# A change to a kernel

A Trainium2 kernel in raw Bass. Each change is traced through the code before it is run; then its result is given, and at the end why.

## The inputs

The reference program's inputs, by name, type and shape:

~~~text
L0_attn_x: float32 [8, 1024, 256]
L0_attn_Wq: float32 [256, 256]
L0_attn_Wk: float32 [256, 256]
L0_attn_Wv: float32 [256, 256]
L0_attn_Wo: float32 [256, 256]
L0_ffn_q_node_w: float32 [15, 256]
L0_ffn_q_node_b: float32 [15]
L0_ffn_q_w1: float32 [16, 256, 64]
L0_ffn_q_b1: float32 [16, 64]
L0_ffn_q_w2: float32 [16, 64, 256]
L0_ffn_q_b2: float32 [16, 256]
L0_ffn_k_node_w: float32 [15, 256]
L0_ffn_k_node_b: float32 [15]
L0_ffn_k_w1: float32 [16, 256, 64]
L0_ffn_k_b1: float32 [16, 64]
L0_ffn_k_w2: float32 [16, 64, 256]
L0_ffn_k_b2: float32 [16, 256]
L0_ffn_v_node_w: float32 [15, 256]
L0_ffn_v_node_b: float32 [15]
L0_ffn_v_w1: float32 [16, 256, 64]
L0_ffn_v_b1: float32 [16, 64]
L0_ffn_v_w2: float32 [16, 64, 256]
L0_ffn_v_b2: float32 [16, 256]
~~~

## The kernel

This version passes the check below. Parts that the changes do not touch are left out, as marked.

~~~python
from contextlib import ExitStack
import concourse.bass as bass
from concourse import mybir
from concourse.alu_op_type import AluOpType as ALU
ACT = mybir.ActivationFunctionType
F32 = mybir.dt.float32
F32R = mybir.dt.float32r
BF16 = mybir.dt.bfloat16
P = 128
LN_EPS = 1e-5
B, S, C = 8, 1024, 256
HEADS, DH = 16, 16
WIN = 64
HALO = WIN // 2
QT = S // P
NBLK = S // WIN
GH = 8
DV = DH + 1
# ... lines 19 to 22 left out
SPLIT_ROWS = 6 * DH
ROWS = SPLIT_ROWS + 3
NETS = 3
LEAVES, LEAF_W = 16, 64
# ... lines 27 to 29 left out
TILE = 256
# ... lines 31 to 40 left out
PAGE_MORE = 10
SETUP = 2
TRANSFERS = 20
# ... lines 44 to 58 stand in the diff
LAST_TREE, LAST_PLACE, LAST_SCATTER, EARLY_SCATTERS = 0, 7, 25, 6
MAX_AT = (18, 34, 50, 66)
# ... lines 61 to 71 stand in the diff
NODES_AT = (42, 58, 74, 90)
# ... lines 73 to 79 stand in the diff
        "T": 1 <= u < 2 * B,
        "q": 0 <= u + 1 < 2 * B, "k": 0 <= u + 1 < 2 * B, "d": 0 <= u + 1 < 2 * B,
        "X": b + 1 < B,
        "V": 0 <= b < B, "S": 0 <= b < B,
# ... lines 84 to 87 left out
def names_at(b, g):
    if (b, g) in LAST_JOBS:
        return LAST_JOBS[b, g][0]
    return JOBS[g] if b < B else []
# ... lines 92 to 95 left out
def before(kinds, b, g, j):
    n = 0
    for bb in range(-1, B + 2):
        for gg in (0, 1):
            for jj, name in enumerate(names_at(bb, gg)):
                if (bb, gg, jj) >= (b, g, j):
                    return n
                if name[0] in kinds and present(name, bb, gg):
                    n += 1
    return n
ALL_JOBS = "TqkXVSORK"
SPLIT_JOBS = "TqkXR"
def wait(eng, sem, value):
    if isinstance(value, int) and value <= 0:
        return
    eng.wait_ge(sem, value)
def alone(eng):
    eng.nop(nofuse=True)
# ... lines 114 to 119 left out
class Shared:
    def __init__(self, nc, ctx):
        def sb(name, shape, dt=F32):
            return ctx.enter_context(nc.sbuf_tensor(name, shape, dt))
        self.xs = [nc.dram_tensor(f"sorted_x{n}", (IN_ROWS, C), F32).ap() for n in range(NETS)]
        self.ident = sb("ident", [P, P])
# ... lines 126 to 133 left out
    def place_weights(self, slot0):
        def at(name, offset, shape, dt=F32):
# ... lines 136 to 139 left out
    def weight_transfer(self, eng, net, s, k, done):
        _, _, a1, c1, a2, c2 = net
        if k < 2:
            dst = self.w1[s][:, :, 2 + k, :].bitcast(F32)
            src = a1[:, P * k:P * k + P, :].rearrange("l p h -> p l h")
        elif k < 4:
            r = 32 * (k - 2)
            dst, src = self.w1[s][r:r + 1, :, 4, :].bitcast(F32), c1.unsqueeze(0)
        elif k < 12:
            half, ls = (k - 4) // 4, slice(4 * (k % 4), 4 * (k % 4) + 4)
            dst = self.w2[s][64 * half:64 * half + 64, 1, ls].bitcast(F32)
            src = a2[ls].rearrange("l h c -> h l c")
        else:
            ls = slice(2 * (k - 12), 2 * (k - 12) + 2)
            dst = self.b2[s][:, C * ls.start:C * ls.stop]
# ... lines 155 to 160 left out
def window_attention(nc, x, w_q, w_k, w_v, w_o, nets, x1, keep):
    with ExitStack() as ctx:
        def sb(name, shape, dt=F32):
            return ctx.enter_context(nc.sbuf_tensor(name, shape, dt))
        def psum(name, shape):
            return ctx.enter_context(nc.psum_tensor(name, shape, F32))
        def sem(name):
            return ctx.enter_context(nc.semaphore(name))
        ident, neg_half, y = keep.ident, keep.neg_half, keep.y
# ... lines 170 to 183 left out
        neg_one = sb("neg_one", [P, 1])
        ident_b = sb("ident_b", [P, P], BF16)
        outside = sb("outside", [P, WIN], BF16)
        pads = sb("pads", [P, 2], BF16)
        x_in = sb("x_in", [P, QT, C])
        xt_hi = sb("xt_hi", [P, 2, XPAD], F32R)
        xt_lo = sb("xt_lo", [P, 2, XPAD], F32R)
        k_diff = d_parts[:, 2:4, :].rearrange("p a s -> p (a s)").bitcast(F32)
        rest = sb("rest", [P, S // 2])
        row_max = [sb(f"row_max{g}", [P, STEPS]) for g in (0, 1)]
# ... lines 194 to 205 stand in the diff
        rt_hi = sb("rt_hi", [P, 2, 2 * P], F32R)
        rt_lo = sb("rt_lo", [P, 2, 2 * P], F32R)
        node_raw = above[0:NETS * NODE_PAD, 3, 0:C]
# ... lines 209 to 238 left out
        earlier = sb("earlier", [P, P], BF16)
# ... lines 240 to 243 left out
        rstd = sb("rstd", [P, QT])
        p_diff = [psum(f"p_diff{i}", [P, 512]) for i in range(2)]
# ... lines 246 to 251 stand in the diff
        p_job = psum("p_job", [P, 512])
        s_w = sem("weights_loaded")
        s_const = sem("constants_step")
        s_whi = sem("weights_hi")
        s_wlo = sem("weights_lo")
# ... lines 257 to 260 left out
        s_jdone = sem("job_results_out_of_the_bank")
# ... lines 262 to 274 left out
        s_stack = [sem(f"stack_loaded{h}") for h in range(GH)]
# ... lines 276 to 281 left out
        s_e1 = sem("first_exp")
        s_ww = sem("window_weights")
# ... lines 284 to 291 stand in the diff
        s_veps = sem("var_eps_ready")
        s_rstd = sem("rstd_ready")
# ... lines 294 to 393 left out
        def late(b, g, step, lag):
            for age in (1, 0):
                w = 2 * b + g - age
                for h in range(GH):
                    if 0 <= w < 2 * B and QT * h + lag == step + STEPS * age:
                        yield w, w % 2, h
# ... lines 400 to 406 left out
        def _(sp):
# ... lines 408 to 446 left out
            def clear(i, n, r):
                wait_alone(sp, s_nz, 6)
                rows = xs[n][TILE * i:TILE * i + TILE, :].rearrange("(p j) c -> p (j c)", p=P)
# ... lines 450 to 455 left out
            def load_stack(b, g, h):
# ... lines 457 to 462 left out
                rows = slice(h, P, GH)
                half = SPLIT_ROWS // 2
# ... lines 465 to 479 left out
        def _(pool):
            n = 0
            def const(ins):
                nonlocal n
                n += 1
                ins.then_inc(s_const, 1)
            const(nc.gpsimd.memset(ident[:], 0.0))
            const(nc.gpsimd.memset(outside[:], 0.0))
            pool.wait_ge(s_const, 2)
# ... lines 489 to 492 left out
            pool.wait_ge(s_const, 4)
# ... lines 494 to 499 left out
            pool.wait_ge(s_const, 9)
            const(nc.gpsimd.memset(k_stack[SPLIT_ROWS:ROWS, :, HALO:HALO + S], 1.0))
            pool.wait_ge(s_const, 10)
            const(nc.gpsimd.memset(v_tiles[:, :, :, DH:DV], 1.0))
            pool.wait_ge(s_const, 11)
            const(nc.gpsimd.memset(v_tiles[0:HALO, 0, :, DH:DV], 0.0))
            pool.wait_ge(s_const, 12)
            const(nc.gpsimd.memset(v_tiles[HALO:64, VT - 1, :, DH:DV], 0.0))
            pool.wait_ge(s_const, 13)
            const(nc.gpsimd.memset(pads[:], 0.0))
            pool.wait_ge(s_const, 14)
            const(nc.gpsimd.memset(pads[0:HALO, 0:1], OUTSIDE))
            const(nc.gpsimd.memset(pads[P - HALO:P, 1:2], OUTSIDE))
# ... lines 513 to 518 stand in the diff
            pool.wait_ge(s_const, CONSTANTS)
            nc.gpsimd.memset(node_raw, 0.0).then_inc(s_nz, 1)
            nc.gpsimd.memset(node_b[:], 0.0).then_inc(s_nz, 1)
# ... lines 522 to 527 left out
            def table(i):
                if i < LEAVES:
                    nc.gpsimd.memset(leaf_id[:, :, i:i + 1], float(i)).then_inc(s_leaf_id, 1)
            def unit(b, g):
                u = 2 * b + g
                for s in range(STEPS):
# ... lines 534 to 547 left out
                    for j, kind, i in jobs(b, g, s, 3):
                        if kind in PROJ:
# ... lines 550 to 553 left out
                            if kind == "d":
                                pool.wait_ge(s_drest, before("d", b, g, j) + 1)
                            else:
                                pool.wait_ge(s_jdone, before(ALL_JOBS, b, g, j) + 1)
                            alone(pool)
                            nc.gpsimd.tensor_copy(parts[:, 2, cols], rest[:]).then_inc(s_mid, 1)
                            pool.wait_ge(s_mid, k + 1)
                            nc.gpsimd.tensor_tensor(parts[:, low, cols], rest[:], parts[:, 2, cols],
# ... lines 562 to 581 stand in the diff
                    if r < last:
                        pool.wait_ge(s_jdone, before(ALL_JOBS, r + 2, 0, names_at(r + 2, 0).index("K0")) + 1)
                    else:
                        pool.wait_ge(s_jdone, jobs_done + 11)
# ... lines 586 to 592 left out
                if k == 1:
                    nc.gpsimd.tensor_scalar(over[:], over[:], 1.0 / TILE, 0.5 - 0.5 / TILE,
                                            ALU.mult, ALU.add).then_inc(s_page, 1)
                if k == 2:
                    nc.gpsimd.tensor_scalar(over[:], over[:], 0.0, whole, ALU.max, ALU.add).then_inc(s_page, 1)
                if k == 3:
                    nc.gpsimd.tensor_scalar(pages, wide[0], -whole, None, ALU.add).then_inc(s_page, 1)
                if 4 <= k < 8:
                    by, of, to = 1 << (k - 4), (0, 1, 2, 1)[k - 4], (1, 2, 1, 2)[k - 4]
                    nc.gpsimd.tensor_tensor(sums[:, to, :, AHEAD - 1:AHEAD - 1 + LEAVES],
                                            sums[:, of, :, AHEAD - 1:AHEAD - 1 + LEAVES],
                                            sums[:, of, :, AHEAD - 1 - by:AHEAD - 1 - by + LEAVES],
                                            ALU.add).then_inc(s_page, 1)
                if k == 8:
                    nc.gpsimd.tensor_scalar(wide[1], first, float(TILE), None, ALU.mult).then_inc(s_page, 1)
                if k == 9:
                    nc.gpsimd.tensor_tensor(more[:], fresh[:], start, ALU.subtract).then_inc(s_page, 1)
                if k == 10:
                    nc.gpsimd.tensor_tensor(sums[:, 0, :, AHEAD - 1], first[:, :, LEAVES - 1], pages[:, :, LEAVES - 1],
                                            ALU.add).then_inc(s_page, 1)
# ... lines 613 to 616 left out
                if k == 13:
                    nc.gpsimd.tensor_tensor(base, base, step_a[:], ALU.add).then_inc(s_page, 1)
                if k == 14:
                    nc.gpsimd.tensor_scalar(wide[2], pages, float(TILE), None, ALU.mult).then_inc(s_page, 1)
                if k == 15:
                    nc.gpsimd.tensor_tensor(cap, cap, step_a[:], ALU.add).then_inc(s_page, 1)
                if k == 16:
                    nc.gpsimd.tensor_tensor(count, count, got[:], ALU.add).then_inc(s_page, 1)
                if k == 17:
                    nc.gpsimd.tensor_tensor(room, cap, count, ALU.subtract).then_inc(s_page, 1)
                if k == 18:
                    nc.gpsimd.tensor_tensor(into, count, base, ALU.add).then_inc(s_page, 1)
                if k == 19:
                    nc.gpsimd.tensor_tensor(start, cap, base, ALU.add).then_inc(s_page, 1)
            def max_rows(w, i, k):
# ... lines 632 to 639 left out
                wait(pool, s_win, GH * (w - 1) + 2 * i + 2)
                alone(pool)
                for part in range(3):
                    row = SPLIT_ROWS + part
                    pool.dma_start(q_stack[row:row + 1, 2 * i:2 * i + 2, :],
                                   m_parts[:, part, :]).then_inc(s_mrow, 16)
            def values(b, g):
                pool.wait_ge(s_jdone, before(ALL_JOBS, b, 0, JOBS[0].index("V4")) + 1)
                wait(pool, s_pv, GH * (2 * b + g - 1))
                alone(pool)
                hs = slice(GH * g, GH * g + GH)
# ... lines 651 to 667 stand in the diff
                nc.gpsimd.tensor_scalar(var_eps[:], mean_var[:, :, 1], LN_EPS, None, ALU.add).then_inc(s_veps, 1)
                pool.wait_ge(s_veps, b + 1)
                nc.gpsimd.tensor_tensor(rstd[:], var_eps[:], neg_half[:], ALU.pow).then_inc(s_rstd, 1)
            def last_spread(h):
                qs = slice(QT // 2 * h, QT // 2 * h + QT // 2)
                pool.wait_ge(s_mv, QT * last + QT // 2 * (h + 1))
                alone(pool)
                nc.gpsimd.tensor_scalar(var_eps[:, qs], mean_var[:, qs, 1], LN_EPS, None, ALU.add).then_inc(s_veps, 1)
# ... lines 676 to 695 left out
        def _(pe):
            pe.wait_ge(s_const, 3)
# ... lines 698 to 701 left out
            def rank(part):
# ... lines 703 to 706 left out
                for t in range(4 * part, 4 * part + 4):
                    ins = nc.tensor.matmul(ranks[:, t + 1:QT + 1], all_ones[:],
                                           blocks[:, t:t + 1].to_broadcast([P, QT - t, NCOL]),
                                           start=False, stop=t == QT - 1, skip_group_check=True)
                return ins
            def job(b, g, j, kind, i, part):
                u = 2 * b + g
                if part == 0:
                    wait(pe, s_jdone, before(ALL_JOBS, b, g, j))
# ... lines 716 to 722 stand in the diff
                        pe.wait_ge(s_norm, QT * (b - 2 + g) + 2 * i + 2)
                    if kind == "K":
                        pe.wait_ge(s_tree, 1 + TREE * (b - 1))
                if kind == "T":
                    for q in (2 * part, 2 * part + 1):
                        ins = nc.tensor.transpose(p_job[:, P * q:P * q + P], att[:, 4 * i + q, :], ident[:])
# ... lines 729 to 734 left out
                if kind == "X":
                    c, half = i // 2, i % 2
# ... lines 737 to 764 left out
            def unit(b, g):
                cur = 0 <= b < B
                u = 2 * b + g
                if g == 1 and b == -1:
                    pe.wait_ge(s_wlo, 4)
                    pe.wait_ge(s_whi, 4)
                    pe.wait_ge(s_const, CONSTANTS)
# ... lines 772 to 779 left out
                for s in range(STEPS):
# ... lines 781 to 793 left out
                    for part in (0, 1, 2):
                        for j, kind, i in jobs(b, g, s, part):
                            if kind != "d" and (part < 2 or kind == "S"):
                                job(b, g, j, kind, i, part)
# ... lines 798 to 808 stand in the diff
                wait(pe, s_go, k)
                if r == B - 2:
                    four_node_scores(i, p_win).then_inc(s_rn, 1)
                    return
                for t in (0, 1):
                    cols = slice(P * t, P * t + P)
# ... lines 815 to 818 left out
            def four_node_scores(p, bank):
                for t in range(4):
                    cols = slice(HALO + P * (4 * p + t), HALO + P * (4 * p + t) + P)
                    for c in (0, 1):
                        ins = three(bank[:, NCOL * t:NCOL * t + NCOL], xt_hi[:, c, cols], xt_lo[:, c, cols],
                                    node_hi[:, c, :], node_lo[:, c, :], c == 0, c == 1)
# ... lines 825 to 831 stand in the diff
                    ins.then_inc(s_jmm, 1)
                pe.wait_ge(s_above, 2 * B * STEPS)
                pe.wait_ge(s_jdone, before(ALL_JOBS, B, 1, 0))
                for i in range(4):
                    pe.wait_ge(s_jdone, jobs_done + i // 2 + 1)
# ... lines 837 to 842 left out
                pe.wait_ge(s_e1, 2 * 2 * B * GH)
                pe.wait_ge(s_go, decisions_of(last - 1))
                for p in (0, 1):
# ... lines 846 to 853 left out
                    pe.wait_ge(s_jdone, jobs_done + 2 * p + 8)
                    four_node_scores(p, bank_n[p]).then_inc(s_rn, 1)
                pe.wait_ge(s_jdone, jobs_done + 6)
# ... lines 857 to 880 left out
            def window_scores(w, o, h, half):
# ... lines 882 to 884 left out
                wait(pe, s_e1, 2 * k + half)
# ... lines 886 to 892 left out
                nc.tensor.matmul(p_win[:, edge], ident_b[:], pads[:, half:half + 1].to_broadcast([P, WIN]),
                                 start=False, stop=False, skip_group_check=True)
                for n in range(NBLK // 2):
                    i = NBLK // 2 * half + n
                    ins = nc.tensor.matmul(p_win[:, WIN * n:WIN * n + WIN], k_stack[0:ROWS, h, WIN * i:WIN * i + P],
                                           q_stack[0:ROWS, h, WIN * i:WIN * i + WIN], start=False,
                                           stop=n == NBLK // 2 - 1, skip_group_check=True)
                if half == 1:
# ... lines 901 to 925 stand in the diff
            for n in range(NETS):
                ins = nc.tensor.transpose(p_job[0:1, TAB * n:TAB * n + TAB], page_leaf[0:TAB, n:n + 1],
                                          ident[0:TAB, 0:TAB])
            ins.then_inc(s_lt, 1)
        @block.scalar
        def _(act):
# ... lines 932 to 936 left out
            def job(b, g, j, kind, i):
                u = 2 * b + g
                if kind == "d":
                    act.wait_ge(s_kdiff, before("d", b, g, j) + 1)
                    nc.scalar.activation(d_parts[:, 0, :], k_diff, ACT.Copy).then_inc(s_dhi, 1)
                    return
                act.wait_ge(s_jmm, before(ALL_JOBS, b, g, j) + 1)
                if kind == "T":
                    nc.scalar.activation(at_hi[:, 1 - g, 512 * i:512 * i + 512], p_job[:], ACT.Copy).then_inc(s_jact, 1)
# ... lines 946 to 952 left out
                if kind == "X":
                    at = HALO + 512 * (i % 2)
                    nc.scalar.activation(xt_hi[:, i // 2, at:at + 512], p_job[:], ACT.Copy).then_inc(s_jact, 1)
# ... lines 956 to 964 left out
                if kind == "V":
# ... lines 966 to 969 left out
                    nc.scalar.activation(
                        v_tiles[:, 2 * i:2 * i + n, :, 0:DH],
                        p_job[:, 0:C * n].rearrange("p (t h d) -> p t h d", d=DH, h=HEADS),
                        ACT.Copy).then_inc(s_jdone, 1)
            def unit(b, g):
# ... lines 975 to 979 left out
                for s in range(STEPS):
# ... lines 981 to 992 left out
                    for half in (0, 1):
                        for w, o, h in late(b, g, s, EXP_LAGS[half]):
                            first_exponential(GH * w + h, h, half)
                    for w, o, h in late(b, g, s, EXP2_LAG):
                        second_exponential(GH * w + h, h)
            def first_exponential(k, h, half):
# ... lines 999 to 1009 stand in the diff
                    nc.scalar.activation(at_hi[:, 1, 512 * i:512 * i + 512], bank_t[i][:], ACT.Copy).then_inc(s_jact, 1)
                act.wait_ge(s_rn, decisions_of(last - 1))
# ... lines 1012 to 1018 left out
        def _(dve):
            nc.vector.memset(xt_hi[:, :, 0:HALO].bitcast(F32), 0.0)
# ... lines 1021 to 1027 stand in the diff
            for w in range(4):
                dve.wait_ge(s_whi, w + 1)
                for a in (0, 1):
# ... lines 1031 to 1036 stand in the diff
                    dve.wait_ge(s_dhi, before("d", b, g, j) + 1)
                    dve.wait_ge(s_parts, before(PROJ, b, g, j))
                    nc.vector.tensor_tensor(rest[:], k_diff, d_parts[:, 0, :], ALU.subtract).then_inc(s_drest, 1)
                elif kind in SPLIT_JOBS:
                    dve.wait_ge(s_jact, before(SPLIT_JOBS, b, g, j) + 1)
                else:
                    dve.wait_ge(s_jmm, before(ALL_JOBS, b, g, j) + 1)
                if kind == "T":
                    nc.vector.tensor_tensor(at_lo[:, 1 - g, 512 * i:512 * i + 512], p_job[:],
                                            at_hi[:, 1 - g, 512 * i:512 * i + 512].bitcast(F32),
                                            ALU.subtract).then_inc(s_jdone, 1)
                if kind == "R" and b == B - 1 and g == 1:
                    nc.vector.tensor_tensor(four(xt_lo, i), p_job[:].rearrange("p (c n) -> p c n", c=2),
                                            four(xt_hi, i).bitcast(F32), ALU.subtract).then_inc(s_jdone, 1)
                elif kind == "R":
                    nc.vector.tensor_tensor(rt_lo[:], p_job[:].rearrange("p (c n) -> p c n", c=2),
                                            rt_hi[:].bitcast(F32), ALU.subtract).then_inc(s_jdone, 1)
                if kind == "K":
                    wait(dve, s_parts, before(PROJ, b, g, j))
                    rows_of_ranks(b - 2).then_inc(s_jdone, 1)
                if kind == "X":
                    at = HALO + 512 * (i % 2)
                    nc.vector.tensor_tensor(xt_lo[:, i // 2, at:at + 512], p_job[:],
                                            xt_hi[:, i // 2, at:at + 512].bitcast(F32),
                                            ALU.subtract).then_inc(s_jdone, 1)
                if kind in "qk":
                    if kind == "k" and i == 0:
                        dve.wait_ge(s_kfirst, before("d", b, g, j) + 1)
                    wait(dve, s_parts, before(PROJ, b, g, j))
                    parts = {"q": q_parts, "k": k_parts}[kind]
                    nc.vector.tensor_tensor(rest[:], p_job[:], parts[:, int(kind == "q"), 512 * i:512 * i + 512],
                                            ALU.subtract).then_inc(s_jdone, 1)
# ... lines 1069 to 1077 stand in the diff
                    nc.vector.tensor_tensor(y[:, (b - 1) % 2, 2 * i:2 * i + 2].rearrange("p t c -> p (t c)"), p_job[:],
                                            y[:, (b - 1) % 2, 2 * i:2 * i + 2].rearrange("p t c -> p (t c)"),
                                            ALU.add).then_inc(s_jdone, 1)
            def rows_of_ranks(r):
                wait(dve, s_place, PLACE * r)
                wait(dve, s_page, PAGE * r)
                ranks = p_job[:, 0:QT * NCOL].rearrange("p (t k) -> p t k", k=NCOL)
                nc.vector.tensor_copy(got[:], p_job[:, QT * NCOL:(QT + 1) * NCOL]).then_inc(s_pick, 1)
                nc.vector.tensor_tensor(beyond.rearrange("p (t k) -> p t k", k=NCOL), ranks,
                                        room.unsqueeze(1).to_broadcast([P, QT, NCOL]), ALU.is_ge).then_inc(s_pick, 1)
                return nc.vector.tensor_tensor(row.rearrange("p (t n) l -> p t (n l)", n=NETS), ranks,
                                               into.unsqueeze(1).to_broadcast([P, QT, NCOL]), ALU.add)
            def number_pages():
                dve.wait_ge(s_nz, 5)
                nc.vector.tensor_reduce(page_no[:], earlier[:], mybir.AxisListType.X, ALU.add).then_inc(s_state, 1)
                dve.wait_ge(s_state, 3)
                nc.vector.tensor_scalar(page_no[:], page_no[:], -1.0, float(P - 1),
                                        ALU.mult, ALU.add).then_inc(s_state, 1)
# ... lines 1096 to 1147 left out
            def last_outputs(i):
                dve.wait_ge(s_jmm, jobs_done + i + 3)
                rows = y_last[:, 2 * i:2 * i + 2].rearrange("p t c -> p (t c)")
# ... lines 1151 to 1183 left out
            def place(r, k):
# ... lines 1185 to 1204 left out
                if k == 4:
                    nc.vector.tensor_reduce(slot_more[:], row, mybir.AxisListType.X, ALU.add).then_inc(s_place, 1)
                if k == 5:
                    nc.vector.tensor_tensor(slot_f[:], slot_f[:], slot_more[:], ALU.add).then_inc(s_place, 1)
                if k == 6:
# ... lines 1210 to 1212 left out
                    nc.vector.scalar_tensor_tensor(step_b[:].rearrange("p (n l) -> p n l", l=LEAVES), first,
                                                   page_no[:, 0:1], pages, ALU.subtract, ALU.add).then_inc(s_place, 1)
                if k == 7:
                    nc.vector.scalar_tensor_tensor(step_c[:].rearrange("p (n l) -> p n l", l=LEAVES), first,
                                                   page_no[:, 0:1], leaf_id[:], ALU.is_le, ALU.mult).then_inc(s_place, 1)
                if k == 8:
                    nc.vector.scalar_tensor_tensor(step_c[:], step_b[:], 0.0, step_c[:],
                                                   ALU.is_gt, ALU.mult).then_inc(s_place, 1)
                if k == 9:
                    nc.vector.tensor_tensor(owner, owner, step_c[:], ALU.add).then_inc(s_place, 1)
            def row_stats(b, g, j, q):
                dve.wait_ge(s_jdone, before(ALL_JOBS, b, g, j) + 1)
# ... lines 1225 to 1229 left out
            def normalise(b, q):
                dve.wait_ge(s_rstd, b + 1)
                nc.vector.tensor_scalar(y[:, b % 2, q], y[:, b % 2, q], mean_var[:, q, 0:1], rstd[:, q:q + 1],
                                        ALU.subtract, ALU.mult).then_inc(s_norm, 1)
            def unit(b, g):
                cur = 0 <= b < B
                u = 2 * b + g
                if u == 0:
                    nodes_low()
# ... lines 1239 to 1244 stand in the diff
                        dve.wait_ge(s_half, k + 1)
                        alone(dve)
                        nc.vector.tensor_tensor_reduce(
                            out=above[:, s % 4], in0=p_half[s % 3][:], in1=above[:, s % 4], scale=1.0, scalar=-3.0e38,
                            op0=ALU.add, op1=ALU.max, accum_out=row_max[g][:, s:s + 1]).then_inc(s_max, 1)
                    if g == 1 and 1 <= b < B and NORM_FIRST <= s < NORM_FIRST + QT:
                        normalise(b - 1, s - NORM_FIRST)
                    for w, i, k in maxima(b, g, s, 1):
                        dve.wait_ge(s_mhi, k + 1)
                        wait(dve, s_mparts, k)
                        nc.vector.scalar_tensor_tensor(m_rest[:], p_max, -1.0, m_parts[:, 0, :],
                                                       ALU.mult, ALU.subtract).then_inc(s_mrest, 1)
# ... lines 1257 to 1275 left out
                        for k in range(TREE - 1):
                            tree(b - 2, k)
# ... lines 1278 to 1307 stand in the diff
            nc.vector.tensor_reduce(page_leaf[:], owner.rearrange("p (n l) -> p n l", n=NETS),
                                    mybir.AxisListType.X, ALU.add).then_inc(s_owned, 1)
            dve.wait_ge(s_lt, 1)
            nc.vector.tensor_copy(tile_leaf[:].rearrange("o n t -> o (n t)"), p_job[0:1, 0:NETS * TAB])
# ... lines 1312 to 1323 left out
def leaf_attention(nc, x1, nets, out, keep):
    with ExitStack() as ctx:
        def sb(name, shape, dt=F32):
            return ctx.enter_context(nc.sbuf_tensor(name, shape, dt))
        def psum(name, shape):
            return ctx.enter_context(nc.psum_tensor(name, shape, F32))
        def sem(name):
            return ctx.enter_context(nc.semaphore(name))
# ... lines 1332 to 1339 left out
        def at(name, offset, shape, dt=F32):
# ... lines 1341 to 1355 left out
        ident = keep.ident
# ... lines 1357 to 1383 left out
        s_wlo = [sem(f"weights_lo{n}") for n in range(NETS)]
# ... lines 1385 to 1412 left out
        s_av = sem("weighted_values")
        s_inv = sem("inverse_mass")
# ... lines 1415 to 1464 left out
        def value_halves(g):
            b, k = g // QT, g % QT
            at = (5, 7) if b == 0 else (3, 5)
# ... lines 1468 to 1535 left out
        def _(pe):
# ... lines 1537 to 1621 left out
            def weighted_values(g):
                b = g // QT
                pe.wait_ge(s_plo, 2 * (g + 1))
                if g % QT == 0:
                    pe.wait_ge(s_vlo, 2 * (b + 1))
                wait(pe, s_y, g)
                for t in range(QT):
                    ins = three(p_out[:, 0:C], pt_hi[:, g % 2, t, :], pt_lo[:, g % 2, t, :],
                                val_hi[b % 2][:, t, :], val_lo[b % 2][:, t, :], t == 0, t == QT - 1)
                ins.then_inc(s_av, 1)
# ... lines 1632 to 1746 left out
        def _(dve):
# ... lines 1748 to 1766 left out
            def hidden(j):
                dve.wait_ge(s_hhi, j + 1)
                rows = slice(0, LEAF_W)
# ... lines 1770 to 1868 left out
~~~

## The check

Each version is built for the chip and then run in the instruction-level simulator with its race detector on. The run must end, and the outputs must be finite and agree with the reference within bounds. A version can fail by a data race, a semaphore race, a deadlock, NaN or inf, wrong values, a read of memory that it has not written, or a refusal by the build. The simulator fills memory that was never written with NaN and refuses most reads of bytes that still belong to an earlier tile.

## Change 1, to the kernel above

~~~diff
--- before.py
+++ after.py
@@ -44,15 +44,15 @@
 SLOT = 69632
 PIECES = 6
 JOBS = {
-    0: ["V0", "V1", "V2", "R3", "V3", "V4", "S0", "q0", "q1", "k0", "k1", "d0", "T0", "T1", "K0", "X0", "X1"],
-    1: ["O0", "O1", "O2", "O3", "X2", "X3", "R0", "q0", "q1", "k0", "k1", "d0", "T0", "T1", "R1", "R2"],
+    0: ["V0", "V1", "V2", "R3", "V3", "V4", "S0", "q0", "T0", "T1", "q1", "k0", "k1", "d0", "K0", "X0", "X1"],
+    1: ["O0", "O1", "O2", "O3", "X2", "X3", "R0", "q0", "T0", "T1", "q1", "k0", "k1", "d0", "R1", "R2"],
 }
 START = {
-    0: [0, 4, 8, 12, 16, 20, 24, 28, 32, 36, 40, 44, 45, 49, 53, 57, 61],
-    1: [0, 4, 8, 12, 16, 20, 24, 28, 32, 36, 40, 44, 45, 49, 53, 61],
+    0: [0, 4, 8, 12, 16, 20, 24, 28, 32, 36, 40, 44, 48, 52, 53, 57, 61],
+    1: [0, 4, 8, 12, 16, 20, 24, 28, 32, 36, 40, 44, 48, 52, 53, 61],
 }
 LAST_JOBS = {
-    (B - 1, 1): (["O0", "O1", "O2", "O3", "R0", "R1", "R2", "R3", "T0", "T1"], [0, 4, 8, 12, 29, 33, 37, 41, 45, 49]),
+    (B - 1, 1): (["O0", "O1", "O2", "O3", "R0", "R1", "T0", "T1", "R2", "R3"], [0, 4, 8, 12, 24, 28, 32, 36, 40, 44]),
     (B, 0): (["K0"], [4]),
 }
 LAST_NODES = (42, 58)
@@ -61,11 +61,12 @@
 PROJ = "qkd"
 WIN_LAGS = (29, 31)
 EXP_LAGS, EXP2_LAG = (30, 32), 33
-BASE_LAG = 34
-PV_LAGS = (34, 35, 36, 37)
-TOTAL_LAG, PAIR_LAG = 38, 39
+PV_LAG, TOTAL_LAG, TURN_LAG, ATT_LAG = 35, 36, 39, 39
 VALUES_AT = (24, 45)
-SUM_COPY_AT = 61
+GROUPS, GROUP_ROWS = 4, 32
+GROUP_BLOCKS = NBLK // GROUPS
+TURN_ROWS = GROUP_ROWS * (GROUPS - 1) + DV
+TURN_AT = 4
 OUTSIDE = -30000.0
 STATS_LAGS = 3, 4, 5
 SPREAD_AT, NORM_FIRST = 18, 20
@@ -73,7 +74,7 @@
 TREE_AT, PLACE_AT, SCATTER_AT, SCATTER_EVERY = 27, 56, 74, 4
 PLACE_STEPS = [0, 1, 2, 13, 14, 15, 17, 65, 66, 67]
 STACK_INC = 16 * 6
-CONSTANTS = 19
+CONSTANTS = 21
 def present(name, b, g):
     u = 2 * b + g
     return {
@@ -194,12 +195,16 @@
         m_parts = sb("m_parts", [2 * QT, 3, P], BF16)
         m_rest = sb("m_rest", [2 * QT, P])
         v_tiles = sb("v_tiles", [P, VT, HEADS, DV])
-        v_win = [sb(f"v_win{g}", [P, NBLK, GH, DV]) for g in (0, 1)]
-        v_sum = [sb("v_sum0", [P, HEADS, DV]), sb("v_sum1", [P, GH, DV])]
-        w_win = sb("w_win", [P, 2, S])
-        w_raw = w_win[:].rearrange("p n (a c) -> p n a c", c=C).rearrange("p n (m a) c -> p (n m) a c", a=2)
-        total = sb("total", [P, 2, 2 * QT, DV])
-        inv = sb("inv", [P, 2, 2 * QT])
+        v_flat = [sb(f"v_win{g}", [P, NBLK * GH * DV + GROUP_ROWS - DV]) for g in (0, 1)]
+        v_win = [v[:, 0:NBLK * GH * DV].rearrange("p (i h d) -> p i h d", h=GH, d=DV) for v in v_flat]
+        v_row = sb("v_row", [P, HEADS, DV])
+        v_total = sb("v_total", [P, 2, HEADS])
+        own_row = sb("own_row", [P, GROUP_ROWS])
+        w_win = sb("w_win", [P, 2, NBLK, WIN + 1])
+        w_raw = w_win[:].rearrange("p n i j -> p (n i j)")[:, 0:2 * S].rearrange("p (w a c) -> p w a c", a=2, c=C)
+        fixed = sb("fixed_values", [P, 2, GROUP_BLOCKS])
+        total = sb("total", [P, 2, GROUP_BLOCKS * WIN])
+        inv = sb("inv", [P, 2, GROUPS])
         att = sb("att", [P, QT, P])
         at_hi = sb("at_hi", [P, 2, S], F32R)
         at_lo = sb("at_lo", [P, 2, S], F32R)
@@ -246,6 +251,8 @@
         p_half = [psum(f"p_half{i}", [P, 512]) for i in range(3)]
         p_win = psum("p_win", [P, 512])
         p_pv = psum("p_pv", [P, 512])
+        p_values = p_pv[:, 0:GROUP_BLOCKS * (WIN + 1)].rearrange("p (c j) -> p c j", j=WIN + 1)
+        p_turn = p_pv[:, 256:512].rearrange("p (n j e) -> p n j e", n=2, e=GROUP_ROWS)
         p_max = p_win[0:2 * QT, 384:512]
         p_node = p_win[:, 0:2 * NETS * NODE_PAD]
         p_raw = p_half[0][:, 0:2 * NETS * NODE_PAD]
@@ -284,8 +291,11 @@
         s_pv = sem("pv_done")
         s_tot = sem("totals")
         s_inv = sem("inverse")
-        s_att = sem("attention_pair")
-        s_vsum1 = sem("v_sum_copied")
+        s_att = sem("attention_head")
+        s_turn = sem("totals_turned")
+        s_base = sem("values_outside_the_windows")
+        s_own = sem("own_row_step")
+        s_vtot = sem("value_totals")
         s_vwin = [sem(f"v_win_loaded{g}") for g in (0, 1)]
         s_stats = sem("stats_ready")
         s_mv = sem("mean_var_ready")
@@ -513,6 +523,8 @@
             pool.wait_ge(s_const, 16)
             const(nc.gpsimd.memset(neg_one[:], -1.0))
             const(nc.gpsimd.tensor_copy(ident_b[:], ident[:]))
+            for v in v_flat:
+                const(nc.gpsimd.memset(v[:, NBLK * GH * DV:], 0.0))
             assert n == CONSTANTS - 1
             pool.wait_ge(s_const, CONSTANTS - 1)
             nc.gpsimd.memset(v_tiles[64:P, VT - 1, :, DH:DV], 0.0).then_inc(s_const, 1)
@@ -562,20 +574,12 @@
                                                     ALU.subtract).then_inc(s_parts, 1)
                             copy, of = (0, 1) if kind == "q" else (3, 2)
                             nc.gpsimd.tensor_copy(parts[:, copy, cols], parts[:, of, cols]).then_inc(s_twice, 1)
-                    for w, o, h in late(b, g, s, PAIR_LAG):
-                        if h % 2:
-                            pair(b, g, w, h // 2)
                     for r, n, t in scatters(b, g, s):
                         pool.wait_ge(s_slot, r + 1)
                         pool.wait_ge(s_clear[r], 16 * (pages_by(r) - (pages_by(r - 1) if r else 0)))
                         keep.scatter(pool, r, n, t, s_scat[r % 2])
                     for r, k in paging(b, g, s):
                         new_pages(r, k)
-                    if s == SUM_COPY_AT and g == 0 and 0 <= b < B:
-                        pool.wait_ge(s_jdone, before(ALL_JOBS, b, 0, JOBS[0].index("S0")) + 1)
-                        wait(pool, s_tot, 2 * GH * b)
-                        alone(pool)
-                        nc.gpsimd.tensor_copy(v_sum[1][:], v_sum[0][:, GH:HEADS, :]).then_inc(s_vsum1, 1)
             def new_pages(r, k):
                 if k == 0:
                     pool.wait_ge(s_state, 2)
@@ -651,17 +655,6 @@
                 pool.dma_start(v_win[g][:, 0::2], v_tiles[:, 0:VT - 1, hs]).then_inc(s_vwin[g], 16)
                 pool.dma_start(v_win[g][0:64, 1::2], v_tiles[64:P, 0:VT - 1, hs]).then_inc(s_vwin[g], 16)
                 pool.dma_start(v_win[g][64:P, 1::2], v_tiles[0:64, 1:VT, hs]).then_inc(s_vwin[g], 16)
-            def pair(b, g, w, p):
-                k = 4 * w + p
-                pool.wait_ge(s_inv, k + 1)
-                if p == 0:
-                    wait(pool, s_jdone, before(ALL_JOBS, w // 2, w % 2, names_at(w // 2, w % 2).index("T1") + 1))
-                t = total[:, p % 2].rearrange("p (a q) d -> p a q d", a=2)
-                r = inv[:, p % 2].rearrange("p (a q) -> p a q", a=2).unsqueeze(3).to_broadcast([P, 2, QT, DH])
-                dst = att[:, :, 32 * p:32 * p + 32].rearrange("p q (a d) -> p a q d", a=2)
-                for a in (0, 1):
-                    ins = nc.gpsimd.tensor_tensor(dst[:, a], t[:, a, :, 0:DH], r[:, a], ALU.mult)
-                ins.then_inc(s_att, 1)
             def spread(b):
                 pool.wait_ge(s_mv, QT * (b + 1))
                 alone(pool)
@@ -716,7 +709,7 @@
                     if j and names_at(b, g)[j - 1] == "k1":
                         wait(pe, s_kdiff, before("k", b, g, j) // 2)
                     if kind == "T":
-                        pe.wait_ge(s_att, 4 * u)
+                        pe.wait_ge(s_att, GH * u)
                     if kind == "X":
                         pe.wait_ge(s_x, 16 * (b + 2))
                     if kind == "R":
@@ -798,11 +791,10 @@
                     for half in (0, 1):
                         for w, o, hh in late(b, g, s, WIN_LAGS[half]):
                             window_scores(w, o, hh, half)
-                    for w, o, hh in late(b, g, s, BASE_LAG):
-                        minus_blocks(w, o, hh)
-                    for part in range(len(PV_LAGS)):
-                        for w, o, hh in late(b, g, s, PV_LAGS[part]):
-                            weighted_values(w, o, hh, part)
+                    for w, o, hh in late(b, g, s, TURN_LAG):
+                        turn(GH * w + hh)
+                    for w, o, hh in late(b, g, s, PV_LAG):
+                        weighted_values(w, o, hh)
             def node_scores(r, i, k):
                 pe.wait_ge(s_jdone, before(ALL_JOBS, *route_job(r, i)) + 1)
                 wait(pe, s_e1, 2 * heads_before(nodes_start(r, i)))
@@ -825,7 +817,7 @@
                 return ins
             def last_batch():
                 pe.wait_ge(s_max, 2 * B * STEPS)
-                pe.wait_ge(s_att, 4 * 2 * B)
+                pe.wait_ge(s_att, GH * 2 * B)
                 for i in (0, 1):
                     for q in range(4):
                         ins = nc.tensor.transpose(bank_t[i][:, P * q:P * q + P], att[:, 4 * i + q, :], ident[:])
@@ -901,25 +893,28 @@
                     ins.then_inc(s_win, 1)
                 else:
                     ins.then_inc(s_win0, 1)
-            def minus_blocks(w, o, h):
+            def weighted_values(w, o, h):
+                k = GH * w + h
                 if h == 0:
                     pe.wait_ge(s_vwin[o], 24 * (w - o) + 48)
-                wait(pe, s_tot, GH * w + h)
-                nc.tensor.matmul(p_pv[:, 0:2 * QT * DV].rearrange("p (i d) -> p i d", d=DV),
-                                 neg_one[:].to_broadcast([P, P]), v_win[o][:, :, h, :], start=True, stop=False,
-                                 skip_group_check=True)
-            def weighted_values(w, o, h, part):
-                k = GH * w + h
-                if part == 0:
-                    pe.wait_ge(s_ww, k + 1)
-                n = QT // len(PV_LAGS)
-                for t in range(n * part, n * part + n):
-                    ins = nc.tensor.matmul(p_pv[:, 2 * DV * t:2 * DV * t + 2 * DV].rearrange("p (n d) -> p n d", n=2),
-                                           w_win[:, h % 2, P * t:P * t + P],
-                                           v_win[o][:, 2 * t:2 * t + 2, h, :], start=False, stop=t == QT - 1,
-                                           skip_group_check=True)
-                if part == len(PV_LAGS) - 1:
-                    ins.then_inc(s_pv, 1)
+                pe.wait_ge(s_ww, k + 1)
+                wait(pe, s_att, k)
+                for c in range(GROUP_BLOCKS):
+                    for j in range(GROUPS):
+                        i = GROUP_BLOCKS * j + c
+                        at = DV * (GH * i + h)
+                        ins = nc.tensor.matmul(p_values[GROUP_ROWS * j:GROUP_ROWS * j + GROUP_ROWS, c, :],
+                                               v_flat[o][:, at:at + GROUP_ROWS], w_win[:, h % 2, i, :],
+                                               start=True, stop=True, skip_group_check=True)
+                ins.then_inc(s_pv, 1)
+            def turn(k):
+                pe.wait_ge(s_tot, k + 1)
+                wait(pe, s_att, k)
+                for n in (0, 1):
+                    at = 256 + P * n + TURN_AT
+                    ins = nc.tensor.transpose(p_pv[:, at:at + TURN_ROWS], total[0:TURN_ROWS, k % 2, P * n:P * n + P],
+                                              ident[0:TURN_ROWS, 0:TURN_ROWS])
+                ins.then_inc(s_turn, 1)
             batches(unit)
             last_batch()
             pe.wait_ge(s_owned, 1)
@@ -999,11 +994,15 @@
                 act.wait_ge(s_win if half else s_win0, k + 1)
                 if half == 0:
                     wait(act, s_pv, k - 1)
-                nc.scalar.activation(w_win[:, h % 2, 512 * half:512 * half + 512], p_win[:], ACT.Exp,
+                if k == 0:
+                    act.wait_ge(s_own, 1)
+                nc.scalar.activation(w_win[:, h % 2, NBLK // 2 * half:NBLK // 2 * half + NBLK // 2, 0:WIN],
+                                     p_win[:].rearrange("p (i j) -> p i j", j=WIN), ACT.Exp,
                                      scale=DH ** -0.5).then_inc(s_e1, 1)
             def second_exponential(k, h):
                 act.wait_ge(s_e1, 2 * k + 2)
-                nc.scalar.activation(w_win[:, h % 2], w_win[:, h % 2], ACT.Exp).then_inc(s_ww, 1)
+                weights = w_win[:, h % 2, :, 0:WIN]
+                nc.scalar.activation(weights, weights, ACT.Exp).then_inc(s_ww, 1)
             def last_batch():
                 for i in (0, 1):
                     act.wait_ge(s_jmm, jobs_done + i + 1)
@@ -1021,7 +1020,6 @@
             nc.vector.memset(xt_hi[:, :, HALO + S:XPAD].bitcast(F32), 0.0)
             nc.vector.memset(xt_lo[:, :, 0:HALO].bitcast(F32), 0.0)
             nc.vector.memset(xt_lo[:, :, HALO + S:XPAD].bitcast(F32), 0.0)
-            nc.vector.memset(v_sum[0][:, :, DH:DV], float(S))
             nc.vector.memset(sel[:, QT * NETS:, :], 0.0).then_inc(s_tree, 1)
             nc.vector.memset(state[:], 0.0).then_inc(s_state, 1)
             nc.vector.memset(sums[:], 0.0).then_inc(s_state, 1)
@@ -1031,6 +1029,14 @@
                     ins = nc.vector.tensor_tensor(columns(w_lo[:, w, a], w), by_head(w_raw[:, w, a]),
                                                   columns(w_hi[:, w, a], w).bitcast(F32), ALU.subtract)
                 ins.then_inc(s_wlo, 1)
+            dve.wait_ge(s_wlo, 4)
+            nc.vector.memset(w_win[:, :, :, WIN:WIN + 1], -1.0).then_inc(s_own, 1)
+            dve.wait_ge(s_const, 3)
+            nc.vector.tensor_reduce(own_row[:], ident[:].rearrange("p (j e) -> p e j", e=GROUP_ROWS),
+                                    mybir.AxisListType.X, ALU.add).then_inc(s_own, 1)
+            dve.wait_ge(s_own, 2)
+            nc.vector.tensor_scalar(v_row[:, :, DH], own_row[:, DH:DV].to_broadcast([P, HEADS]), float(S), None,
+                                    ALU.mult).then_inc(s_own, 1)
             def job(b, g, j, kind, i):
                 u = 2 * b + g
                 if kind == "d":
@@ -1069,9 +1075,15 @@
                     if kind == "k" and i == 1:
                         nc.vector.tensor_tensor(k_diff, k_diff, p_job[:], ALU.subtract).then_inc(s_kdiff, 1)
                 if kind == "S":
-                    wait(dve, s_vsum1, b)
-                    nc.vector.tensor_copy(v_sum[0][:, :, 0:DH],
-                                          p_job[:, 0:C].rearrange("p (h d) -> p h d", d=DH)).then_inc(s_jdone, 1)
+                    wait(dve, s_vtot, b)
+                    nc.vector.tensor_tensor(v_row[:, :, 0:DH], p_job[:, 0:C].rearrange("p (h d) -> p h d", d=DH),
+                                            own_row[:, 0:DH].unsqueeze(1).to_broadcast([P, HEADS, DH]),
+                                            ALU.mult).then_inc(s_jdone, 1)
+                    dve.wait_ge(s_own, 3)
+                    dve.wait_ge(s_jdone, before(ALL_JOBS, b, g, j) + 1)
+                    wait(dve, s_tot, GH * (2 * b - 2))
+                    nc.vector.tensor_reduce(v_total[:, b % 2], v_row[:], mybir.AxisListType.X,
+                                            ALU.add).then_inc(s_vtot, 1)
                 if kind == "O":
                     if i == 0:
                         dve.wait_ge(s_xres, 16 * b)
@@ -1239,6 +1251,10 @@
                     number_pages()
                 for s in range(STEPS):
                     h, q = s // QT, s % QT
+                    for w, o, hh in late(b, g, s, ATT_LAG):
+                        inverse(GH * w + hh)
+                    for w, o, hh in late(b, g, s, TOTAL_LAG):
+                        outside_values(w, o, hh)
                     if cur:
                         k = STEPS * u + s
                         dve.wait_ge(s_above, k + 1)
@@ -1278,30 +1294,38 @@
                     for r, k in placing(b, g, s):
                         place(r, k)
                     for w, o, hh in late(b, g, s, TOTAL_LAG):
-                        totals(b, w, o, hh)
-                    for w, o, hh in late(b, g, s, PAIR_LAG):
-                        if hh % 2:
-                            k = GH * w + hh
-                            dve.wait_ge(s_tot, k + 1)
-                            nc.vector.reciprocal(inv[:, hh // 2 % 2],
-                                                 total[:, hh // 2 % 2, :, DH]).then_inc(s_inv, 1)
-            def totals(b, w, o, h):
+                        totals(w, o, hh)
+                    for w, o, hh in late(b, g, s, ATT_LAG):
+                        attention(w, hh)
+            def outside_values(w, o, h):
                 k = GH * w + h
+                if h == 0:
+                    dve.wait_ge(s_vtot, w // 2 + 1)
                 dve.wait_ge(s_pv, k + 1)
-                if h % 2 == 0:
-                    wait(dve, s_att, 4 * w + h // 2 - 1)
-                if h == 0 and o == 0:
-                    dve.wait_ge(s_jdone, before(ALL_JOBS, w // 2, 0, JOBS[0].index("S0")) + 1)
-                if h == 0 and o == 1:
-                    dve.wait_ge(s_vsum1, w // 2 + 1)
-                bank = p_pv[:, 0:2 * QT * DV].rearrange("p (q n d) -> p q n d", n=2, d=DV)
-                for n in (0, 1):
-                    rows = slice(64 * n, 64 * n + 64)
-                    ins = nc.vector.tensor_tensor(total[rows, h // 2 % 2, QT * (h % 2):QT * (h % 2) + QT, :],
-                                                  bank[rows, :, n, :],
-                                                  v_sum[o][rows, h, :].unsqueeze(1).to_broadcast([64, QT, DV]),
-                                                  ALU.add)
-                ins.then_inc(s_tot, 1)
+                wait(dve, s_tot, k - 1)
+                nc.vector.tensor_scalar(fixed[:, k % 2], p_values[:, :, WIN],
+                                        v_total[:, w // 2 % 2, GH * o + h:GH * o + h + 1], None,
+                                        ALU.add).then_inc(s_base, 1)
+            def totals(w, o, h):
+                k = GH * w + h
+                dve.wait_ge(s_base, k + 1)
+                wait(dve, s_turn, k - 1)
+                nc.vector.tensor_tensor(total[:, k % 2].rearrange("p (c j) -> p c j", j=WIN), p_values[:, :, 0:WIN],
+                                        fixed[:, k % 2].unsqueeze(2).to_broadcast([P, GROUP_BLOCKS, WIN]),
+                                        ALU.add).then_inc(s_tot, 1)
+            def inverse(k):
+                dve.wait_ge(s_turn, k + 1)
+                wait(dve, s_att, k)
+                nc.vector.reciprocal(inv[:], p_turn[:, :, :, TURN_AT + DH]).then_inc(s_inv, 1)
+            def attention(w, h):
+                k = GH * w + h
+                dve.wait_ge(s_inv, k + 1)
+                if h == 0:
+                    wait(dve, s_jdone, before(ALL_JOBS, w // 2, w % 2, names_at(w // 2, w % 2).index("T1") + 1))
+                nc.vector.tensor_tensor(att[:, :, DH * h:DH * h + DH].rearrange("p (j n) d -> p n j d", n=2),
+                                        p_turn[:, :, :, TURN_AT:TURN_AT + DH],
+                                        inv[:].unsqueeze(3).to_broadcast([P, 2, GROUPS, DH]),
+                                        ALU.mult).then_inc(s_att, 1)
             batches(unit)
             last_batch()
             dve.wait_ge(s_place, PLACE * B)
~~~

### Trace

**Step 1. Inventory.**
- JOBS/START/LAST_JOBS: T0 and T1 move to steps 32 and 36. q1, k0, k1 and d0 move to 40, 44, 48 and 52. In the last unit the order becomes R0 24, R1 28, T0 32, T1 36, R2 40, R3 44.
- Lags: PV 35, TOTAL 36, TURN 39, ATT 39. Groups: 4, of 32 rows and 4 blocks. TURN_ROWS is 113. CONSTANTS is 21.
- SBUF: `v_flat`, `v_row`, `v_total`, `own_row`, `w_win` with 65 columns per block, `fixed`, `total`, `inv`.
- PSUM: `p_values` and `p_turn`, both in `p_pv`.
- Semaphores: `s_turn`, `s_base`, `s_own` and `s_vtot` are new, `s_vsum1` goes, and `s_att` now counts heads.
- Pool: tail memsets added; `pair` and the sum copy removed.
- PE: `minus_blocks` removed, `weighted_values` rewritten, `turn` new, T waits changed.
- ACT: both exponentials write 64 of 65 columns.
- DVE: own-row setup, the S job, `outside_values`, `totals`, `inverse`, `attention`.

**Step 2. Constants and space.** Is the assertion kept? The old n was 18; two memsets make it 20 = CONSTANTS-1. PE waits on CONSTANTS in the unit before window work, so the tails are zero before use. Bytes per partition: v_flat +120, v_sum -1632, v_row +1088, v_total +128, own_row +128, w_win +128, fixed +32, total -128, inv -96. The net is -232 before padding, so space does not grow.

**Step 3. Operands of `weighted_values`.** `at = DV * (GH * i + h)` peaks at 17·127 = 2159. With 32 columns it ends at 2191, exactly the width 2176+15. Columns beyond a head's 17 are the next head, the next block, or the zero tail. All three DMAs of the batch are covered by 24(w-o)+48, so none is unwritten. The output is 32 partitions at 0/32/64/96 and 65 fp32 columns. The Trainium skill's TensorE page names these as the column tile positions. Every matmul uses `start=True, stop=True`, so a cleared written-bit loses no partial sum.

**Step 4. Do the two views of the bank collide?** `p_values` takes columns 0..259, while `p_turn` begins at 256. TURN_AT = 4 makes the transposes write 260..372 and 388..500. Reads take 256+128n+32j+4 up to +20, at most 500. Columns 256..259 belong only to c=3. The bytes are disjoint, but the bank is shared, so the engines still need ordering.

**Step 5. PSUM bank order.** The PSUM page requires guarding by bank and quadrant.
- k=0: PE writes values, s_pv=1. DVE `outside_values(0)` and `totals(0)` read, s_tot=1. `turn(0)` waits for s_tot 1, s_turn=1. `inverse(0)` and `attention(0)` read, s_att=1.
- k=1: `weighted_values` does `wait(pe, s_att, k)`, that is 1.
- k=127 repeats this with 127.

PE never writes while DVE may read; the chain is strict.

**Step 6. SBUF reuse.**
- `total[:, k % 2]`: last read by turn(k-2); `wait(dve, s_turn, k - 1)` covers it.
- `fixed`: totals(k-2) is covered by s_tot k-1.
- `inv`: single, with `wait(dve, s_att, k)` before rewriting and s_inv k+1 before reading.
- `w_win`: half 0 waits for s_pv k-1, which is matmul k-2.
- `v_total[b%2]`: last read by batch b-2, whose final head has s_tot = 8(2b-2), the value waited for.
- `v_row`: s_vtot b covers the previous reduction; own-row column 16 is covered by s_own 3, and the new product by s_jdone.
- `v_win` reload: s_pv 8(2b+g-1) is exactly the end of the previous user.

**Step 7. The -1 columns over `w_raw`.** Does the memset hit weights still being read? The first 2048 elements of `w_win` are the raw weights. DVE waits for s_wlo 4, which follows s_whi 4, so the printed readers are done. ACT waits for s_own 1 at k=0 before overwriting. `own_row` needs `ident`; DVE waits for s_const 3, and the lines that produce the third increment are left out. PE starts on the same count.

**Step 8. Values.** Column 64 of group j, block c gives minus the sum of the block's keys. `own_row` is 1 where p mod 32 = e. Thus `v_total` on partition 32j+e is the sum of V's component e for e<16, 1024 for e=16, and zero above. Adding gives Σ(w-1)v + Σv, with the denominator in row 16. `total[32j+e, 64c+r]` is token 256j+64c+r. Transpose n puts token 256j+128n+p on partition p, which is tile q=2j+n. The `"p (j n) d -> p n j d"` view names that tile. The transpose reads 113 partitions, all written, and its junk rows are finite.

**Step 9. Instruction forms.** `attention` has three free dimensions with one PSUM input. The removed Pool code split its product into two; is one instruction too large? The DVE operand page lists three 3-D patterns for tensor_tensor. The SBUF page keeps partitions apart from the step pairs, so three free dimensions fit by that reading. Other new operations have at most two free dimensions and at most one PSUM tensor. The scalar is [P,1].

**Step 10. Deadlock by steps.** Head k has PV at 8k+35, fed by ACT at +33 and attention(k-1) at +31. Totals come at +36. DVE's `inverse` at the top of step +39 waits for PE's `turn` in the same step. Can PE be behind DVE there? Those steps are 7 mod 8. PE jobs run parts 0 and 1 (S also part 2) from steps ≡0 mod 4 or 53, 57, 61, so none falls there. `window_scores` half 1 does, but waits for ACT's +38 exponential. Score lines are left out; three `p_half` banks point to waits on earlier DVE steps. No printed cycle appears.

**Step 11. T and `att`.** Head 7 of unit u-1 finishes at step 31 of unit u; T0 starts at 32 with GH·u. Head 0 of unit u rewrites `att` at 39, last in DVE's loop, after T1's DVE job (started at 36, so due by 39). The wait names T1 and closes the overwrite. The last unit has T1 too, and `last_batch` waits for 128.

**Step 12. Moved projections.** q0, q1, k0, k1, d0 keep their relative order and, in JOBS[0], still precede X. k1's second read of `p_job` follows its s_jdone increment, and the printed s_kdiff guard names only d0, a job PE skips. Is the next PE job newly exposed? The gap was 40→45 and is now 48→53. The step distance is equal, but the ordering lines are left out, so some doubt remains. K0's DVE at 55 waits for d's Pool part at 55, in the same step. R0 at 24 needs normalisation from step 21. `route_job` is left out. R indices in JOBS are unchanged, but R2 and R3 in the last unit shift from 6,7 to 8,9; a name-based lookup would follow them.

**Step 13. Weighing.** No printed line yields a fault. The riskiest new access is PE rewriting `p_pv` after DVE's reads, closed by `wait(pe, s_att, k)`. Residual risks are the unseen job order around k1 and `route_job`, then a stall in SP's unseen order. The forecast is a pass.

Verdict before the run: it passes the check (chance of passing: 75 in 100).

### Result

The version passed the check. It also gave the right result on a Trainium2 chip.

## Why change 1 passed

A near version failed with a data race:

~~~text
PsumBankConflict: PSUM bank conflict (core 0): PE WRITE(p_pv) and the earlier DVE READ(p_pv) both use PSUM bank 6, partitions 0-31, and nothing orders them: the earlier instruction is DVE instruction #3185 and engine PE is only synchronized with DVE instructions through #3184.
Prior Instruction I-29454 : DVE TensorTensor wait:S[inverse]>=124 out=[dt.float32@att_set+48:[[1024, 128], [128, 2], [256, 4], [1, 16]]] in=[dt.float32@p_pv_set+260:[[512, 128], [32, 8], [1, 16]], dt.float32@inv_set:[[8, 128], [1, 8], [0, 16]]] op=AluOpType.mult  update:S[attention_head]++1
[cut]
~~~

From that version to this one:

~~~diff
--- before.py
+++ after.py
@@ -899,5 +899,5 @@
                     pe.wait_ge(s_vwin[o], 24 * (w - o) + 48)
                 pe.wait_ge(s_ww, k + 1)
-                wait(pe, s_tot, k)
+                wait(pe, s_att, k)
                 for c in range(GROUP_BLOCKS):
                     for j in range(GROUPS):
~~~

The tightest place is the bank `p_pv`, which now holds both `p_values` and `p_turn`. Their bytes are disjoint. The PSUM page's rule is that two engines must not touch one bank and quadrant at once, whatever the columns.

`weighted_values(k)` writes the bank on PE, while `attention(k-1)` still reads `p_turn` on DVE. The line `wait(pe, s_att, k)` holds PE until that read completes.

The near version had `wait(pe, s_tot, k)` there, which covers only `totals(k-1)`. `inverse(k-1)` and `attention(k-1)` come after it. The message's DVE read waits for `S[inverse]>=124` and writes `att` at offset 48, so it is `attention` for k = 123, h = 3.

The message does not print the PE instruction. It is likely a matmul of `weighted_values(124)`, for which `s_tot` 124 sufficed. `turn(124)` waits for `s_att` 124 in both versions.

Step numbers suggest why it surfaced so late. `attention(123)` falls at 8·123+39 = 1023, the last step of unit 15. The next values, at 1027, lie past the units with `cur` work, whose PE and DVE waits likely ordered earlier heads by accident.

The trace in hindsight. The forecast was right. Step 5 decided it: it ran the chain of `s_pv`, `s_tot`, `s_turn` and `s_att` and quoted the deciding wait. Step 4 had already separated disjoint bytes from a shared bank.

The SBUF sum of -232, the end at column 2191, columns 260..372 and 388..500, and the `s_tot` count 8(2b-2) all recount.

Steps 7, 10 and 12 rested partly on left-out lines: the third `s_const` increment, the score waits, `route_job` and the order after k1. Step 12's "K0's DVE at 55" also needs the unprinted part schedule. The pass settles those doubts for the simulator, and step 9's on the three-free-dimension product. The right result on the chip is a separate run.

To carry over. When two views with disjoint columns are put in one PSUM bank, check that the other engine's next write waits for the last read of either view, not just of the view being rewritten. Include the drain steps, where other work no longer orders the engines by accident.
